# A change to a kernel

A Trainium2 kernel in raw Bass. Each change is traced through the code before it is run; then its result is given, and at the end why.

## The inputs

The reference program's inputs, by name, type and shape:

~~~text
x: float32 [4, 512, 512]
ctx_1024: float32 [4, 512, 256]
mask_BxS2_bf1: bool [4, 512]
L0_attn_Wq_w: float32 [512, 512]
L0_attn_Wq_b: float32 [512]
L0_attn_Wk_w: float32 [32, 512]
L0_attn_Wk_b: float32 [32]
L0_attn_Wv_w: float32 [32, 512]
L0_attn_Wv_b: float32 [32]
L0_xattn_Wq: float32 [128, 256]
L0_xattn_bq: float32 [128]
L0_xattn_Wk: float32 [128, 256]
L0_xattn_bk: float32 [128]
L0_ffn_gate_up_packed: int32 [2816, 64]
L0_ffn_gate_up_scales: float16 [4, 2816]
L0_ffn_down_packed: int32 [512, 176]
L0_ffn_down_scales: float16 [11, 512]
L1_attn_Wqkv_w: float32 [1536, 512]
L1_attn_Wqkv_b: float32 [1536]
L1_attn_out_w: float32 [512, 512]
L1_attn_out_b: float32 [512]
L1_xattn_Wq: float32 [512, 2048]
L1_xattn_Wk: float32 [256, 1024]
L1_xattn_Wv: float32 [256, 1024]
L1_xattn_Wo: float32 [2048, 512]
L1_ffn_Wr: float32 [32, 512]
L1_ffn_U: float32 [32, 512, 16]
L1_ffn_V: float32 [32, 16, 512]
L1_ffn_attr: float32 [32, 32]
L1_ffn_Wa: float32 [1, 32]
~~~

## The kernel

This version passes the check below. Parts that the changes do not touch are left out, as marked.

~~~python
from contextlib import ExitStack
import concourse.bass as bass
from concourse import mybir
P = 128
F32 = mybir.dt.float32
F32R = mybir.dt.float32r
BF16 = mybir.dt.bfloat16
F16 = mybir.dt.float16
I32 = mybir.dt.int32
U32 = mybir.dt.uint32
U8 = mybir.dt.uint8
ALU = mybir.AluOpType
ACT = mybir.ActivationFunctionType
AX = mybir.AxisListType
B, S, D = 4, 512, 512
QT = S // P
T = B * QT
KC = D // P
TOK = B * S
NH, HD = 16, 32
C = 256
CC = C // P
class State:
# ... lines 24 to 35 left out
    def sems(self, *names):
        return [self.sem(n) for n in names]
def tensors(nc, stack):
    def sb(name, shape, dt):
        return stack.enter_context(nc.sbuf_tensor(name, shape, dt))
    def ps(name, shape, dt=F32):
        return stack.enter_context(nc.psum_tensor(name, shape, dt))
    return sb, ps
def reached(eng, sem, count):
    if not (isinstance(count, int) and count <= 0):
        eng.wait_ge(sem, count)
def setup(st, x_in):
    nc = st.nc
    x_loaded, zeroed, made = st.sems("x_loaded", "ident_zeroed", "ident_made")
# ... lines 50 to 64 left out
class Preparation:
    def __init__(self, st, loads, jobs, fills):
        self.st, self.loads, self.jobs, self.fills, self.banks = st, loads, jobs, fills, []
        self.loaded, self.filled, self.turned, self.hi_done, self.lo_done = st.sems(
            "w_loaded", "w_filled", "w_turned", "w_hi", "w_lo")
# ... lines 70 to 77 left out
    def turn(self, pe, j):
        sources, hi, lo = self.jobs[j]
        bank = self.banks[j % len(self.banks)]
        if j == 0:
            pe.wait_ge(self.loaded, 16 * len(self.loads))
        if j >= len(self.banks):
            pe.wait_ge(self.lo_done, j - len(self.banks) + 1)
        at = 0
        for s in sources:
            rows, cols = s.shape
            last = pe.transpose(bank[0:cols, at:at + rows], s, self.st.ident[0:rows, 0:rows])
            at += rows
        last.then_inc(self.turned, 1)
# ... lines 91 to 99 left out
    def take_hi(self, act, j):
        v, hi, lo = self.view(j)
        if j == 0 and self.fills:
            act.wait_ge(self.filled, len(self.fills))
        act.wait_ge(self.turned, j + 1)
        act.activation(hi, v, ACT.Copy).then_inc(self.hi_done, 1)
    def take_lo(self, dve, j):
        v, hi, lo = self.view(j)
        if j == 0 and self.fills:
            dve.wait_ge(self.filled, len(self.fills))
        dve.wait_ge(self.hi_done, j + 1)
        dve.tensor_tensor(lo, v, hi.bitcast(F32), ALU.subtract).then_inc(self.lo_done, 1)
# ... lines 112 to 132 left out
def norm_to_features(st, name, loads=(), jobs=(), fills=()):
    nc = st.nc
    R = 4
    var_ready, std_ready, chain, xn_ready, turned, hi_done, bank_free = st.sems(
        "var_ready", "std_ready", "norm_chain", "xn_ready", "x_turned", "xT_hi_done", "x_bank_free")
    prep = Preparation(st, loads, jobs, fills)
    with ExitStack() as stack:
        sb, ps = tensors(nc, stack)
# ... lines 141 to 145 left out
        with nc.Block() as block:
# ... lines 147 to 155 left out
            def _(dve):
# ... lines 157 to 160 left out
                def normalise(t):
                    if t >= R:
                        dve.wait_ge(bank_free, t - R + 1)
                    dve.tensor_scalar(xn[t % R][:], st.x[:, t, :], mv[:, 3, t:t + 1], mv[:, 4, t:t + 1], ALU.mult,
                                      ALU.add).then_inc(xn_ready, 1)
# ... lines 166 to 194 left out
def project(st, name, wT_hi, wT_lo, bias, kinds, q_dram, k_dram, v, vh):
# ... lines 196 to 206 left out
    with ExitStack() as stack:
        sb, ps = tensors(nc, stack)
# ... lines 209 to 213 left out
        with nc.Block() as block:
            @block.tensor
            def _(pe):
                pe.sem_inc(v_turned, 2)
# ... lines 218 to 242 left out
            def _(act):
                act.sem_inc(vT_ready, 2)
# ... lines 245 to 257 left out
            def _(dve):
                dve.sem_inc(lo_done, NQK)
                dve.sem_inc(v_read, 1)
# ... lines 261 to 275 left out
            def _(sp):
                for s in range(2):
                    sp.sem_inc(stored[s], 32)
                with sp.Fori(0, B) as b:
                    for f in range(NQK):
# ... lines 281 to 283 left out
                        for part, tile in enumerate((hi, lo)):
                            sp.dma_start(dram[part, f0 * P:f0 * P + n, bass.ds(b * S, S)], tile[f % 2][0:n, :].bitcast(F32))\
                                .then_inc(stored[f % 2], 16)
                for s in range(2):
                    sp.wait_ge(stored[s], 32 * (B * in_slot[s] + 1))
def attend(st, name, q_dram, k_dram, v, per_head, out):
    nc = st.nc
# ... lines 291 to 326 stand in the diff
            with eng.Fori(1, N // R - 1) as j:
                for s in range(R):
# ... lines 329 to 334 stand in the diff
                def load(i, s):
                    b, h = i // NH, i % NH
                    cols, rows = bass.ds(b * S, S), bass.ds(h * HD, HD)
                    krows = rows if per_head else slice(0, HD)
                    sp.dma_start(qs[s][0:HD, :].bitcast(F32), q_dram[0, rows, cols]).then_inc(loaded[s], 16)
                    sp.dma_start(qs[s][HD:3 * HD, :].bitcast(F32), q_dram[:, rows, cols]).then_inc(loaded[s], 16)
                    sp.dma_start(ks[s][0:2 * HD, :].bitcast(F32), k_dram[:, krows, cols]).then_inc(loaded[s], 16)
                    sp.dma_start(ks[s][2 * HD:3 * HD, :].bitcast(F32), k_dram[0, krows, cols]).then_inc(loaded[s], 16)
                for s in range(R):
                    load(s, s)
                with sp.Fori(1, N // R) as j:
                    for s in range(R):
                        i = R * j + s
                        sp.wait_ge(scored, 2 * (i - R + 1))
                        load(i, s)
            @block.tensor
            def _(pe):
                def maxes(i, s, half):
                    if half == 0:
                        pe.wait_ge(loaded[s], 64 // R * (i - s) + 64)
                    pe.wait_ge(max_read, 2 * i + half + 1)
                    for q in range(2):
                        c = (2 * half + q) * P
# ... lines 358 to 368 stand in the diff
                    pe.wait_ge(exp_done, 2 * i + half + 1)
                    for kt in (2 * half, 2 * half + 1):
# ... lines 371 to 563 stand in the diff
    nc = st.nc
    kinds = ["q"] * KC + ["k", "v"]
    q_dram = nc.dram_tensor("l0_q", (2, D, TOK), F32).ap()
    k_dram = nc.dram_tensor("l0_k", (2, HD, TOK), F32).ap()
    with ExitStack() as outer:
        sb, _ = tensors(nc, outer)
# ... lines 570 to 575 stand in the diff
            with ExitStack() as loading:
                sb, _ = tensors(nc, loading)
                wq = sb("l0_wq", [P, KC, D], F32)
                wkv = sb("l0_wkv", [HD, 2, D], F32)
                loads = [(wq[:], Wq_w.rearrange("(f p) d -> p f d", p=P)),
                         (wkv[:, 0, :], Wk_w), (wkv[:, 1, :], Wv_w),
                         (bias[:, 0:KC], Wq_b.rearrange("(f p) -> p f", p=P)),
                         (bias[0:HD, KC:KC + 1], column(Wk_b)), (bias[0:HD, KC + 1:KC + 2], column(Wv_b))]
                jobs = [([wq[:, f, c * P:(c + 1) * P] for f in range(KC)],
                         wT_hi[:, c, 0:D], wT_lo[:, c, 0:D]) for c in range(KC)]
                jobs += [([wkv[:, n, c * P:(c + 1) * P]], wT_hi[:, c, D + n * P:D + n * P + HD],
                          wT_lo[:, c, D + n * P:D + n * P + HD]) for c in range(KC) for n in range(2)]
# ... lines 588 to 591 left out
def load_context(st, ctx_in, ctxT_hi, ctxT_lo, more_loads, more_jobs, name):
    with ExitStack() as stack:
        sb, _ = tensors(st.nc, stack)
# ... lines 595 to 598 left out
                for b in range(B) for c in range(CC)]
        norm_to_features(st, name, loads, jobs + more_jobs)
def feature_attention(st, ctx_in, Wq, bq, Wk, bk):
    nc = st.nc
# ... lines 603 to 608 stand in the diff
        wT_lo = sb("fa_wT_lo", [P, CC, 2 * P], F32R)
        bias = sb("fa_bias", [P, 2], F32)
        with ExitStack() as loading:
# ... lines 612 to 622 left out
        rden = sb("fa_rden", [P, QT], F32)
# ... lines 624 to 627 left out
        turn = [ps(f"fa_turn{n}", [P, 512]) for n in range(2)]
        worked, work_read, hi_done, scored, nmax_ready, exp_done, rden_done, prob_ready, turned, att_hi, turn_read = \
            st.sems("worked", "work_read", "hi_done", "scored", "nmax_ready", "exp_done", "rden_done", "prob_ready",
# ... lines 631 to 635 left out
        with nc.Block() as block:
            @block.tensor
            def _(pe):
# ... lines 639 to 649 left out
                def energies(b):
                    pe.wait_ge(work_read, qk_use(b, 1) + 1)
                    for q in range(QT):
# ... lines 653 to 655 left out
                        last.then_inc(scored, 1)
                def turn_attention(b):
                    pe.wait_ge(prob_ready, b + 1)
                    for k in range(QT):
# ... lines 660 to 664 left out
                        last.then_inc(turned, 1)
                def mix(b, t):
# ... lines 667 to 686 left out
            def _(act):
# ... lines 688 to 698 left out
                for b in range(B):
                    for k in range(QT):
                        act.wait_ge(turned, QT * b + k + 1)
                        act.activation(attT_hi[:, k, :], turn[k % 2][:], ACT.Copy).then_inc(att_hi, 1)
# ... lines 703 to 706 left out
            def _(dve):
                def take_qk(b):
                    for n in range(2):
                        dve.wait_ge(hi_done, 2 * b + n + 1)
                        dve.scalar_tensor_tensor(lo[n][:], work[n][:], bias[:, n:n + 1], hi[n][:].bitcast(F32),
                                                 ALU.add, ALU.subtract).then_inc(work_read, 1)
                def maxima(b):
                    if b:
                        dve.wait_ge(exp_done, QT * b)
                    for q in range(QT):
                        dve.wait_ge(scored, QT * b + q + 1)
                        dve.tensor_reduce(nmax[:, q:q + 1], energy[:, q, :], AX.X, ALU.max, negate=True)\
                            .then_inc(nmax_ready, 1)
                def normalise(b):
                    dve.wait_ge(exp_done, QT * b + QT)
                    if b:
                        dve.wait_ge(prob_ready, b)
                    dve.reciprocal(rden[:], den[:]).then_inc(rden_done, 1)
                    dve.wait_ge(rden_done, b + 1)
                    for q in range(QT):
                        last = dve.tensor_scalar(prob[:, q, :], prob[:, q, :], rden[:, q:q + 1], None, ALU.mult)
                    last.then_inc(prob_ready, 1)
# ... lines 729 to 735 left out
                for b in range(B):
                    for k in range(QT):
                        dve.wait_ge(att_hi, QT * b + k + 1)
                        dve.tensor_tensor(attT_lo[:, k, :], turn[k % 2][:], attT_hi[:, k, :].bitcast(F32),
                                          ALU.subtract).then_inc(turn_read, 1)
# ... lines 741 to 748 left out
def turn_scales(nc, st, scale, gate_up_scales, down_scales, weights):
    NC = scale.shape[2]
    with ExitStack() as stack:
        sb, ps = tensors(nc, stack)
# ... lines 753 to 758 left out
        s32_ready, s_turned = st.sems("s32_ready", "s_turned")
        with nc.Block() as block:
# ... lines 761 to 771 left out
            def _(dve):
# ... lines 773 to 777 left out
                for row, by in enumerate((4.0, -1.0)):
                    dve.tensor_scalar(scale[:, row, :, 0:2, :], gu, by, None, ALU.mult)
                    dve.tensor_scalar(scale[:, row, :, 2, :], dn, by, None, ALU.mult)
def packed_ffn(st, gate_up_packed, gate_up_scales, down_packed, down_scales):
    nc = st.nc
    I = gate_up_packed.shape[0] // 2
    NC = I // P
    WORDS = D // 8
# ... lines 786 to 791 stand in the diff
        csc = sb("ffn_csc", [P, 2, 3 * KC], F32)
        turn_scales(nc, st, scale, gate_up_scales, down_scales,
                    [(packed[:], gate_up_packed.rearrange("(f p) w -> p f w", p=P)),
# ... lines 795 to 808 left out
        turn = [ps(f"ffn_turn{s}", [P, 512]) for s in range(2)]
# ... lines 810 to 812 left out
        mag_in, mag_ready, sgn_ready, csc_ready, f_ready, scaled, w_ready, turned, w_hi, turn_read = st.sems(
            "mag_in", "mag_ready", "sgn_ready", "csc_ready", "f_ready", "scaled", "w_ready", "turned",
            "w_hi", "turn_read")
        gu_done, silu_done, h_ready, h_hi_done, h_lo_done, y_done, y_read, y_zero, sq_done, ms_ready, rms_ready = \
            st.sems("gu_done", "silu_done", "h_ready", "h_hi_done", "h_lo_done", "y_done", "y_read", "y_zero",
# ... lines 818 to 824 left out
        with nc.Block() as block:
# ... lines 826 to 829 left out
            def _(pe):
                def turn_weights(c, n):
# ... lines 832 to 836 left out
                    last.then_inc(turned, 1)
# ... lines 838 to 892 left out
            def _(act):
                act.sem_inc(silu_done, 2)
                def scale_weights(c):
                    act.wait_ge(csc_ready, c + 1)
                    act.wait_ge(f_ready, c + 1)
                    for n in range(3):
                        for k in range(KC):
                            col = n * KC + k
                            last = act.activation(w32[:, n, k * P:(k + 1) * P], w32[:, n, k * P:(k + 1) * P],
                                                  ACT.Identity, bias=csc[:, 1, col:col + 1],
                                                  scale=csc[:, 0, col:col + 1])
                    last.then_inc(scaled, 1)
                def take_hi(c, s, n):
                    act.wait_ge(turned, 3 * c + n + 1)
                    dst = dn_hi[s][:] if n == 2 else gu_hi[s][:, n, :, :].rearrange("p k f -> p (k f)")
                    act.activation(dst, turn[n % 2][:], ACT.Copy).then_inc(w_hi, 1)
# ... lines 909 to 946 left out
            def _(dve):
# ... lines 948 to 970 left out
                def values(c):
# ... lines 972 to 987 left out
                def take_lo(c, s, n):
                    dve.wait_ge(w_hi, 3 * c + n + 1)
                    hi, lo = (dn_hi[s][:], dn_lo[s][:]) if n == 2 else \
                        (x[s][:, n, :, :].rearrange("p k f -> p (k f)") for x in (gu_hi, gu_lo))
                    dve.tensor_tensor(lo, turn[n % 2][:], hi.bitcast(F32), ALU.subtract).then_inc(turn_read, 1)
                def hidden(c, b, part):
                    u = B * c + b
                    if part == 0:
                        dve.wait_ge(silu_done, u + 3)
                        dve.wait_ge(gu_done, 2 * u + 2)
                        dve.tensor_tensor(h32[b % 2][:], u_bank[b % 2][:], sl[b % 2][:], ALU.mult).then_inc(h_ready, 1)
# ... lines 999 to 1054 left out
                dve.tensor_scalar(ss[:, 1, :], ss[:, 0, :], 1.0 / D, 1e-6, ALU.mult, ALU.add).then_inc(ms_ready, 1)
                dve.wait_ge(rms_ready, 1)
                dve.reciprocal(ss[:, 3, :], ss[:, 2, :]).then_inc(ms_ready, 1)
                dve.wait_ge(ms_ready, 2)
# ... lines 1059 to 1061 left out
def turn_tile(eng_pe, bank, source, ident):
    for c in range(KC):
        last = eng_pe.transpose(bank[:, c * P:(c + 1) * P], source[:, c * P:(c + 1) * P], ident)
    return last
def layer1_attention(st, Wqkv_w, Wqkv_b, out_w, out_b):
    nc = st.nc
    kinds = ["q"] * KC + ["k"] * KC + ["v"] * KC
    q_dram = nc.dram_tensor("l1_q", (2, D, TOK), F32).ap()
    k_dram = nc.dram_tensor("l1_k", (2, D, TOK), F32).ap()
    with ExitStack() as outer:
        sb, _ = tensors(nc, outer)
        v = sb("l1_v", [P, T, NH, HD], F32)
        ow_hi = sb("l1_ow_hi", [P, KC, D], F32R)
        ow_lo = sb("l1_ow_lo", [P, KC, D], F32R)
# ... lines 1076 to 1081 stand in the diff
            raw = v[:].rearrange("p t h d -> p (t h d)").rearrange("p (f d) -> p f d", d=D)
            sources = [Wqkv_w[n * D:(n + 1) * D, :] for n in range(3)] + [out_w]
            loads = [(raw[:, n * KC:(n + 1) * KC, :], w.rearrange("(f p) d -> p f d", p=P))
                     for n, w in enumerate(sources)]
            loads.append((bias[:], Wqkv_b.rearrange("(f p) -> p f", p=P)))
            loads.append((out_bias[:], out_b.rearrange("(a d) -> a d", a=1).to_broadcast([P, D])))
            parts = [[w[:, :, n * D:(n + 1) * D] for w in (wT_hi, wT_lo)] for n in range(3)] + [(ow_hi, ow_lo)]
            jobs = [([raw[:, n * KC + f, c * P:(c + 1) * P] for f in range(KC)], hi[:, c, :], lo[:, c, :])
                    for n, (hi, lo) in enumerate(parts) for c in range(KC)]
            norm_to_features(st, "l1a", loads, jobs)
            project(st, "l1p", wT_hi, wT_lo, bias, kinds, q_dram, k_dram, v, P // HD)
# ... lines 1093 to 1095 left out
def sb_tensor(nc, stack, name, shape, dt=F32):
    return stack.enter_context(nc.sbuf_tensor(name, shape, dt))
def output_projection(st, ao, w_hi, w_lo, bias):
    nc = st.nc
    with ExitStack() as stack:
        sb, ps = tensors(nc, stack)
# ... lines 1102 to 1104 left out
        turn = [ps(f"op_turn{s}", [P, D]) for s in range(2)]
        bank = [ps(f"op_bank{s}", [P, D]) for s in range(2)]
        copied, turned, hi_done, lo_done, done, read, biased = st.sems(
            "op_copied", "op_turned", "op_hi", "op_lo", "op_done", "op_read", "op_biased")
        with nc.Block() as block:
# ... lines 1110 to 1115 left out
            def _(pe):
                def turn_a(t, s):
                    pe.wait_ge(copied, t + 1)
                    pe.wait_ge(lo_done, t + 1)
                    turn_tile(pe, turn[s], a32[s], st.ident[:]).then_inc(turned, 1)
# ... lines 1121 to 1139 left out
            def _(act):
                act.sem_inc(done, 2)
                with act.Fori(0, T // 2) as j:
                    for s in range(2):
                        t = 2 * j + s
                        act.wait_ge(turned, t + 1)
                        act.wait_ge(done, t + 1)
                        act.activation(a_hi[s][:], turn[s][:], ACT.Copy).then_inc(hi_done, 1)
            @block.vector
            def _(dve):
                dve.sem_inc(lo_done, 2)
                dve.sem_inc(read, 2)
# ... lines 1152 to 1155 left out
                def take_lo(t, s):
                    dve.wait_ge(hi_done, t + 1)
                    dve.tensor_tensor(a_lo[s][:], turn[s][:], a_hi[s][:].bitcast(F32), ALU.subtract)\
                        .then_inc(lo_done, 1)
# ... lines 1160 to 1167 left out
                with dve.Fori(0, T // 2 - 1) as j:
                    for s in range(2):
                        t = 2 * j + s
                        copy(t + 2, s)
                        take_lo(t + 1, 1 - s)
                        add(t, s)
                take_lo(T - 1, 1)
                add(T - 2, 0)
                add(T - 1, 1)
def routed_mixture(st, Wr, U, V, attr, Wa, out):
    nc = st.nc
    NS, R = Wr.shape[0], U.shape[2]
    F = NS * R
    FC = F // P
# ... lines 1182 to 1187 stand in the diff
        u_lo = sb("mix_u_lo", [P, KC, F], F32R)
        v32 = sb("mix_v32", [P, FC, D], F32)
        v_hi = sb("mix_v_hi", [P, FC, D], F32R)
        v_lo = sb("mix_v_lo", [P, FC, D], F32R)
# ... lines 1192 to 1213 left out
        first = sc
# ... lines 1215 to 1230 left out
        v_hi_done, made, scored, sc_read, sc_turned, sc_taken, chain, e_in, e_out, aw_in, aw_out, g_ready, g_turned, \
            gT_hi_done, gT_done = st.sems(
                "v_hi_done", "made", "scored", "sc_read", "sc_turned", "sc_taken", "mix_chain", "e_in", "e_out",
                "aw_in", "aw_out", "g_ready", "g_turned", "gT_hi_done", "gT_done")
        hu_done, hu_copied, spread_done, z_made, z_hi_done, z_lo_done, out_done, x_ready, stored = st.sems(
            "hu_done", "hu_copied", "spread_done", "z_made", "z_hi_done", "z_lo_done", "out_done", "x_ready",
            "stored")
        with nc.Block() as block:
            @block.gpsimd
            def _(pool):
                pool.iota(number[:, 0, :], pattern=[[1, NS]], base=0, channel_multiplier=0,
                          allow_small_or_imprecise_dtypes=True).then_inc(made, 1)
                pool.memset(spread[:], 1.0).then_inc(made, 1)
                pool.wait_ge(made, 2)
                pool.affine_select(out=spread[:], in_=spread[:], compare_op=ALU.is_ge, fill=0.0, base=0,
                                   pattern=[[1, F]], channel_multiplier=-R).then_inc(made, 1)
                pool.wait_ge(made, 3)
                pool.affine_select(out=spread[:], in_=spread[:], compare_op=ALU.is_ge, fill=0.0, base=R - 1,
                                   pattern=[[-1, F]], channel_multiplier=R).then_inc(made, 1)
                for w in (gT_hi, gT_lo):
                    pool.memset(w[:].bitcast(F32), 0.0).then_inc(made, 1)
            @block.tensor
            def _(pe):
# ... lines 1254 to 1288 left out
                def mix(b, s, q):
# ... lines 1290 to 1359 left out
            def _(dve):
# ... lines 1361 to 1369 left out
                for c in range(FC):
                    dve.wait_ge(v_hi_done, FC)
                    dve.tensor_tensor(v_lo[:, c, :], v32[:, c, :], v_hi[:, c, :].bitcast(F32), ALU.subtract)\
                        .then_inc(v_hi_done, 1)
# ... lines 1374 to 1385 left out
                dve.tensor_tensor(e[:], sc[:], top[:, :, 0:1].to_broadcast(full), ALU.subtract).then_inc(e_in, 1)
                link(dve.tensor_copy(idx_f[:], idx[:, :, 0:2]))
                dve.wait_ge(made, 6)
# ... lines 1389 to 1409 left out
                dve.tensor_tensor(g[:], g[:], over(den, 3, full), ALU.mult).then_inc(g_ready, 1)
# ... lines 1411 to 1415 left out
                def batch(b, s, first):
                    for c in range(FC):
# ... lines 1418 to 1420 left out
                        dve.tensor_tensor(z[c % 2], g_bank[c % 2][:], hu[c % 2], ALU.mult).then_inc(z_made, 1)
# ... lines 1422 to 1444 left out
def over(rows, n, shape):
    return rows[:, n, :].rearrange("p (t a) -> p t a", a=1).to_broadcast(shape)
def cross_attention(st, ctx_in, mask, Wq, Wk, Wv, Wo):
    nc = st.nc
    HX = 128
    G = Wk.shape[1] // HX
    NR = Wq.shape[1] // HX // G
    NU = G * B
    LOW = -1e30
# ... lines 1454 to 1459 stand in the diff
        mask8 = sb("xa_mask8", [P, B, S], U8)
        mask_bias = sb("xa_mask_bias", [P, S], F32)
        PIECE = KC // 2 * NR * HX
        assert PIECE == 2 * CC * HX == D
# ... lines 1464 to 1477 left out
        pT_hi = sb("xa_pT_hi", [P, QT - 1, S], F32R)
        pT_lo = sb("xa_pT_lo", [P, QT - 1, S], F32R)
# ... lines 1480 to 1485 left out
        o_bank = ps("xa_o_bank", [P, S])
        out_bank = ps("xa_out_bank", [P, D])
        mask_in, mask_ready, maximum_next, rounding_next, raw_in_0, raw_in_1, split, weighed_first = st.sems(
            "mask_in", "mask_ready", "maximum_next", "rounding_next", "raw_in_0", "raw_in_1", "split", "weighed_first")
        k_done, k_hi_done, k_lo_done, vT_done, vT_copied, v_done, v_hi_done, v_lo_done, q_done, q_hi_done, \
            q_lo_done = st.sems("k_done", "k_hi_done", "k_lo_done", "vT_done", "vT_copied", "v_done", "v_hi_done",
                                "v_lo_done", "q_done", "q_hi_done", "q_lo_done")
        scored, maxed, exp_done, clamped, inverted, turned, pT_hi_done, pT_lo_done, weighed, o_hi_done, o_lo_done, \
            out_done, added = st.sems("scored", "maxed", "exp_done", "clamped", "inverted", "turned", "pT_hi_done",
# ... lines 1495 to 1512 left out
        with nc.Block() as block:
            @block.sync
            def _(sp):
                def load(g):
                    for i, n in enumerate(STAGING):
# ... lines 1518 to 1529 left out
                        else:
                            sp.dma_start(raw[n][:], Wo[bass.ds((g * NR + i - 3) * HX, HX), :]).then_inc(raw_in[n], 16)
# ... lines 1532 to 1538 left out
            def _(pool):
                def rounded(eng, hi, raw):
                    eng.sem_inc(rounding_next, 1)
# ... lines 1542 to 1565 left out
            def _(pe):
# ... lines 1567 to 1618 left out
                def weigh(u, s, r, kt):
                    n = NR * u + r
                    pe.wait_ge(pT_lo_done, QT * n + kt + 1)
                    if kt == 0:
                        reached(pe, o_lo_done, n)
                        pe.wait_ge(v_lo_done, u + 1)
                    keys = slice(kt * HX, (kt + 1) * HX)
                    for m, (v, p_) in enumerate(((v_hi, pT_hi), (v_hi, pT_lo), (v_lo, pT_hi))):
                        last = pe.matmul(o_bank[:], v[s][:, keys], p_[:, kt % (QT - 1), :], start=(kt == 0 and m == 0),
                                         stop=(kt == QT - 1 and m == 2))
                    if kt == 0:
                        last.then_inc(weighed_first, 1)
                    if kt == QT - 1:
                        last.then_inc(weighed, 1)
# ... lines 1633 to 1780 left out
            def _(dve):
                def take_lo(hi_done, count, lo, bank, hi, lo_done):
                    dve.wait_ge(hi_done, count)
                    dve.tensor_tensor(lo, bank, hi.bitcast(F32), ALU.subtract).then_inc(lo_done, 1)
# ... lines 1785 to 1876 left out
        st = State(nc, ctx)
# ... lines 1878 to 1902 left out
~~~

## The check

Each version is built for the chip and then run in the instruction-level simulator with its race detector on. The run must end, and the outputs must be finite and agree with the reference within bounds. A version can fail by a data race, a semaphore race, a deadlock, NaN or inf, wrong values, a read of memory that it has not written, or a refusal by the build. The simulator fills memory that was never written with NaN and refuses most reads of bytes that still belong to an earlier tile. The race detector takes semaphore waits and drains, with what follows from them, as order. Queue order serves between TensorE's matmuls and transposes, except in the row-tile case below; on another engine it does not order a compute instruction's write after an earlier compute instruction's read, whatever the distance. It also counts as data races, when nothing orders them, two engines on one PSUM bank and 32-partition quadrant, reads included; two matmuls from different row tiles of one tiling mode into one bank and quadrant; and two Pool instructions in which different Q7 cores both read or both write the same 16 partitions, the cores being counted from each operand's start partition. A wait on an engine's compute instruction covers its earlier compute instructions. Most reads of SBUF or PSUM bytes last written under another tensor's name are refused, padding included.

## Change 1, to the kernel above

~~~diff
--- before.py
+++ after.py
@@ -291,36 +291,31 @@
     N = B * NH
     scale = HD ** -0.5
     STK = 3 * HD
-    maxed, max_read, mrow_in, mrow_turned, mrow_ready, scored, exp_done, weighed, o_read = st.sems(
-        "maxed", "max_read", "mrow_in", "mrow_turned", "mrow_ready", "scored", "exp_done", "weighed", "o_read")
-    turned, oT_ready = st.sems("turned", "oT_ready")
-    max_hi_done, rden_done, on_done, made, v_staged, v_hi_done, split_next, pT_hi_done, pT_lo_done, cleared, \
-        last_lo_done, ks_made, vs_cleared, vs_made = st.sems(
-        "max_hi_done", "rden_done", "on_done", "made", "v_staged", "v_hi_done", "split_next", "pT_hi_done",
-        "pT_lo_done", "cleared", "last_lo_done", "ks_made", "vs_cleared", "vs_made")
     R = 4
+    W = 2 * HD
+    maxed, max_read, ms_ready, mrow_turned, mrow_ready, scored, exp_done, weighed, oT_ready, turned, o_read = st.sems(
+        "maxed", "max_read", "ms_ready", "mrow_turned", "mrow_ready", "scored", "exp_done", "weighed", "oT_ready",
+        "turned", "o_read")
+    max_hi_done, rden_done, on_done, ks_made, vs_cleared, vs_made, v_staged, oT_cleared = st.sems(
+        "max_hi_done", "rden_done", "on_done", "ks_made", "vs_cleared", "vs_made", "v_staged", "oT_cleared")
     loaded = st.sems(*(f"qk_loaded_{s}" for s in range(R)))
     add = out is st.x
     with ExitStack() as stack:
         sb, ps = tensors(nc, stack)
-        qs, ks = ([st.xT_hi[:, row, s * S:(s + 1) * S] for s in range(R)] for row in (2, 3))
-        pT_hi, pT_lo = ([w[:, s, :].rearrange("p (k q) -> p k q", k=QT) for s in range(2)]
-                        for w in (st.xT_hi, st.xT_lo))
-        pT = [sb(f"{name}_pT{s}", [P, QT, S], F32) for s in range(2)]
+        qs, ks = ([sb(f"{name}_{side}{s}", [P, S], F32R) for s in range(R)] for side in "qk")
+        pT = [sb(f"{name}_pT{s}", [P, QT, S], F32) for s in range(R)]
         mx = sb(f"{name}_mx", [P, QT, 1], F32)
-        ms = sb(f"{name}_ms", [P, QT, P], F32R)
-        rden = sb(f"{name}_rden", [P, QT, 1], F32)
+        ms = [sb(f"{name}_ms{s}", [P, QT, 2], F32R) for s in range(2)]
+        rden = sb(f"{name}_rden", [P, QT, 2, 1], F32)
         warm = sb(f"{name}_warm", [P, 1], F32)
-        on = sb(f"{name}_on", [P, QT, HD], F32)
-        vs = [sb(f"{name}_vs{s}", [P, QT, P], F32R) for s in range(2)]
-        OUTS = 2 * HD + 1
-        fold = sb(f"{name}_fold", [OUTS, HD + 1], F32)
+        on = sb(f"{name}_on", [P, QT, 2, HD], F32)
+        vs = [sb(f"{name}_vs{s}", [P, QT, 2, W], F32) for s in range(2)]
+        oT = sb(f"{name}_oT", [P, S], F32)
         max_bank = ps(f"{name}_max_bank", [P, 2, S])
         score_bank = ps(f"{name}_score_bank", [P, QT, S])
-        o_bank = ps(f"{name}_o_bank", [P, 512])
+        o_bank = ps(f"{name}_o_bank", [P, S])
         m_bank = ps(f"{name}_m_bank", [P, QT, P])
-        oT = sb(f"{name}_oT", [OUTS, S], F32)
-        o4 = o_bank[:, 0:QT * (HD + 1)].rearrange("p (q d) -> p q d", q=QT)
+        o4 = o_bank[:].rearrange("p (q n d) -> p q n d", q=QT, n=2)
         def rounds(eng, body):
             for s in range(R):
                 body(s, s)
@@ -329,6 +324,10 @@
                     body(R * j + s, s)
             for s in range(R):
                 body(N - R + s, s)
+        def early(i, n):
+            return isinstance(i, int) and i < n
+        def late(i, n):
+            return isinstance(i, int) and i >= N - n
         with nc.Block() as block:
             @block.sync
             def _(sp):
@@ -358,11 +357,11 @@
                         last = pe.matmul(max_bank[:, q, :], qs[s][0:STK, c:c + P], ks[s][0:STK, :],
                                          start=True, stop=True)
                     last.then_inc(maxed, 1)
-                def max_rows(i):
-                    pe.wait_ge(mrow_in, i + 1)
+                def max_rows(i, s):
+                    pe.wait_ge(ms_ready, i + 1)
                     pe.wait_ge(mrow_ready, i + 1)
                     for q in range(QT):
-                        last = pe.matmul(m_bank[:, q, :], ms[:, q, :], st.ident_r[:], start=True, stop=True)
+                        last = pe.matmul(m_bank[0:2, q, :], ms[s % 2][:, q, :], st.ident_r[:], start=True, stop=True)
                     last.then_inc(mrow_turned, 1)
                 def scores(i, s, half):
                     pe.wait_ge(mrow_ready, i + 2)
@@ -371,193 +370,170 @@
                         last = pe.matmul(score_bank[:, kt, :], ks[s][0:STK + 2, kt * P:(kt + 1) * P],
                                          qs[s][0:STK + 2, :], start=True, stop=True)
                     last.then_inc(scored, 1)
-                def weigh(i, s, half):
-                    if half == 0:
-                        pe.wait_ge(v_staged, i + 1)
-                        pe.wait_ge(o_read, i + 1)
-                    pe.wait_ge(pT_lo_done, 2 * i + half + 5)
-                    if half:
-                        pe.wait_ge(last_lo_done, i + 3)
-                    for kt in (2 * half, 2 * half + 1):
-                        for m, part in enumerate((pT_hi, pT_lo)):
-                            last = pe.matmul(o_bank[:], vs[s % 2][:, kt, :], part[s % 2][:, kt, :],
-                                             start=(kt == 0 and m == 0), stop=(kt == QT - 1 and m == 1))
-                    if half:
+                def weigh(i, s, kt):
+                    if kt == 0:
+                        pe.wait_ge(v_staged, i // 2 + 1)
+                        pe.wait_ge(o_read, i // 2 + 1)
+                        pe.wait_ge(exp_done, 2 * i + 6)
+                    for n in range(2):
+                        last = pe.matmul(o_bank[W * n:W * n + W, :], vs[s // 2][:, kt, n, :], pT[s + n][:, kt, :],
+                                         start=(kt == 0), stop=(kt == QT - 1))
+                    if kt == QT - 1:
                         last.then_inc(weighed, 1)
                 def turn(i):
-                    pe.wait_ge(oT_ready, i + 1)
+                    pe.wait_ge(oT_ready, i // 2 + 1)
                     for q in range(QT):
-                        last = pe.matmul(o4[:, q, :], oT[:, q * P:(q + 1) * P], fold[:],
-                                         start=True, stop=True)
+                        last = pe.transpose(o_bank[:, q * P:(q + 1) * P], oT[:, q * P:(q + 1) * P], st.ident[:])
                     last.then_inc(turned, 1)
                 def step(i, s):
-                    first, final = isinstance(i, int) and i == 0, isinstance(i, int) and i == N - 1
+                    ahead = not late(i, 2)
                     scores(i, s, 0)
                     scores(i, s, 1)
-                    if not final:
-                        maxes(i + 1, (s + 1) % R, 1)
-                    if not first:
-                        weigh(i - 1, s - 1, 0)
-                        weigh(i - 1, s - 1, 1)
-                    if not (isinstance(i, int) and i >= N - 2):
-                        maxes(i + 2, (s + 2) % R, 0)
-                    if not final:
-                        max_rows(i + 1)
-                    if not first:
-                        turn(i - 1)
+                    if s % 2 == 0:
+                        if not early(i, 4):
+                            turn(i - 4)
+                        if ahead:
+                            maxes(i + 2, (s + 2) % R, 0)
+                        if not late(i, 1):
+                            max_rows(i + 1, (s + 1) % R)
+                        if not early(i, 2):
+                            weigh(i - 2, (s - 2) % R, 0)
+                            weigh(i - 2, (s - 2) % R, 1)
+                        if ahead:
+                            maxes(i + 2, (s + 2) % R, 1)
+                    else:
+                        if ahead:
+                            maxes(i + 2, (s + 2) % R, 0)
+                        if not early(i, 2):
+                            weigh(i - 3, (s - 3) % R, 2)
+                        if not late(i, 1):
+                            max_rows(i + 1, (s + 1) % R)
+                        if not early(i, 2):
+                            weigh(i - 3, (s - 3) % R, 3)
+                        if ahead:
+                            maxes(i + 2, (s + 2) % R, 1)
                 pe.sem_inc(mrow_turned, 1)
-                pe.sem_inc(weighed, 2)
-                maxes(0, 0, 0)
-                maxes(0, 0, 1)
-                pe.wait_ge(made, 1)
+                for i in range(2):
+                    maxes(i, i, 0)
+                    maxes(i, i, 1)
                 pe.wait_ge(ks_made, 1)
-                max_rows(0)
-                maxes(1, 1, 0)
+                max_rows(0, 0)
                 rounds(pe, step)
-                weigh(N - 1, 1, 0)
-                weigh(N - 1, 1, 1)
-                turn(N - 1)
+                turn(N - 4)
+                for kt in range(QT):
+                    weigh(N - 2, R - 2, kt)
+                turn(N - 2)
             @block.gpsimd
             def _(pool):
-                pool.sem_inc(last_lo_done, 2)
+                pool.memset(oT[:], 0.0).then_inc(oT_cleared, 1)
                 for s in range(R):
                     last = pool.memset(ks[s][STK:STK + 2, :].bitcast(F32), 1.0)
                 last.then_inc(ks_made, 1)
-                pool.wait_ge(ks_made, 1)
                 for w in vs:
-                    last = pool.memset(w[:].bitcast(F32), 0.0)
+                    last = pool.memset(w[:], 0.0)
                 last.then_inc(vs_cleared, 1)
                 pool.wait_ge(vs_cleared, 1)
                 for w in vs:
-                    last = pool.memset(w[:, :, 2 * HD:OUTS].bitcast(F32), 1.0)
+                    last = pool.memset(w[:, :, :, HD:HD + 1], 1.0)
                 last.then_inc(vs_made, 1)
                 pool.wait_ge(vs_made, 1)
-                with pool.Fori(0, N // 2) as j:
+                pool.sem_inc(weighed, 2)
+                with pool.Fori(0, N // 4) as j:
                     for s in range(2):
-                        i = 2 * j + s
-                        pool.wait_ge(weighed, i + 1)
-                        values = v[:, bass.ds(i // NH * QT, QT), i % NH if per_head else 0, :]
-                        pool.tensor_copy(vs[s][:, :, 0:HD], values).then_inc(v_hi_done, 1)
-                        pool.wait_ge(v_hi_done, i + 1)
-                        pool.sem_inc(split_next, 1)
-                        pool.tensor_tensor(vs[s][:, :, HD:2 * HD], values, vs[s][:, :, 0:HD].bitcast(F32),
-                                           ALU.subtract).then_inc(v_staged, 1)
-                        pool.wait_ge(pT_hi_done, 2 * i + 2)
-                        pool.tensor_tensor(pT_lo[s][:, QT - 1, :], pT[s][:, QT - 1, :],
-                                           pT_hi[s][:, QT - 1, :].bitcast(F32), ALU.subtract)\
-                            .then_inc(last_lo_done, 1)
+                        p = 2 * j + s
+                        b, h = p // (NH // 2), p % (NH // 2) * 2
+                        pool.wait_ge(weighed, p + 1)
+                        for n in range(2):
+                            values = v[:, bass.ds(b * QT, QT), bass.ds(h + n, 1) if per_head else slice(0, 1), :]
+                            last = pool.tensor_copy(vs[s][:, :, n:n + 1, 0:HD], values)
+                        last.then_inc(v_staged, 1)
             @block.scalar
             def _(act):
                 act.sem_inc(exp_done, 2)
                 act.sem_inc(mrow_ready, 1)
                 def rows(i, s):
                     act.wait_ge(mrow_turned, i + 2)
-                    act.activation(qs[s][STK:STK + 2, :], m_bank[STK:STK + 2, :, :].rearrange("p q c -> p (q c)"),
+                    act.activation(qs[s][STK:STK + 2, :], m_bank[0:2, :, :].rearrange("p q c -> p (q c)"),
                                    ACT.Copy).then_inc(mrow_ready, 1)
                 def take_oT(i):
-                    act.wait_ge(weighed, i + 3)
-                    act.activation(oT[:], o_bank[0:OUTS, :], ACT.Copy).then_inc(oT_ready, 1)
+                    act.wait_ge(weighed, i // 2 + 3)
+                    act.activation(oT[:], o_bank[:], ACT.Copy).then_inc(oT_ready, 1)
                 def step(i, s):
-                    def take_hi(half):
-                        tiles = slice(2 * half, 2 * half + 2)
-                        act.wait_ge(exp_done, 2 * i + half + 3)
-                        act.wait_ge(weighed, i + 1)
-                        act.activation(pT_hi[s % 2][:, tiles, :], pT[s % 2][:, tiles, :], ACT.Copy)\
-                            .then_inc(pT_hi_done, 1)
+                    if s % 2 == 0 and not early(i, 4):
+                        take_oT(i - 4)
                     for half in range(2):
                         tiles = slice(2 * half, 2 * half + 2)
                         act.wait_ge(scored, 2 * i + half + 1)
-                        act.wait_ge(pT_lo_done, 2 * i + half + 1)
-                        if half:
-                            act.wait_ge(last_lo_done, i + 1)
-                        act.activation(pT[s % 2][:, tiles, :], score_bank[:, tiles, :], ACT.Exp, scale=scale)\
+                        act.wait_ge(weighed, i // 2 + 1)
+                        act.activation(pT[s][:, tiles, :], score_bank[:, tiles, :], ACT.Exp, scale=scale)\
                             .then_inc(exp_done, 1)
-                    take_hi(0)
-                    if not isinstance(i, int) or i >= 1:
-                        take_oT(i - 1)
-                    if not isinstance(i, int) or i < N - 1:
+                    if not late(i, 1):
                         rows(i + 1, (s + 1) % R)
-                    take_hi(1)
                 act.activation(warm[:], st.ident[:, 0:1], ACT.Exp)
+                act.wait_ge(oT_cleared, 1)
                 rows(0, 0)
                 rounds(act, step)
-                take_oT(N - 1)
+                take_oT(N - 4)
+                take_oT(N - 2)
             @block.vector
             def _(dve):
                 def reduce(i, half):
                     if half == 0:
-                        reached(dve, mrow_in, i)
+                        reached(dve, ms_ready, i)
                     dve.wait_ge(maxed, 2 * i + half + 1)
                     dve.tensor_reduce(mx[:, 2 * half:2 * half + 2, 0], max_bank[:], AX.X, ALU.max)\
                         .then_inc(max_read, 1)
-                def split_max(i):
+                def split_max(i, s):
                     dve.wait_ge(max_read, 2 * i + 3)
-                    dve.wait_ge(mrow_turned, i + 1)
-                    dve.tensor_scalar(ms[:, :, STK:STK + 1], mx[:], -1.0, None, ALU.mult).then_inc(max_hi_done, 1)
+                    reached(dve, mrow_turned, i)
+                    dve.tensor_scalar(ms[s % 2][:, :, 0:1], mx[:], -1.0, None, ALU.mult).then_inc(max_hi_done, 1)
                     dve.wait_ge(max_hi_done, i + 1)
-                    dve.scalar_tensor_tensor(ms[:, :, STK + 1:STK + 2], mx[:], -1.0,
-                                             ms[:, :, STK:STK + 1].bitcast(F32), ALU.mult, ALU.subtract)\
-                        .then_inc(mrow_in, 1)
-                def invert(i):
-                    dve.wait_ge(turned, i + 1)
-                    dve.reciprocal(rden[:], o4[:, :, HD:HD + 1]).then_inc(rden_done, 1)
+                    dve.scalar_tensor_tensor(ms[s % 2][:, :, 1:2], mx[:], -1.0, ms[s % 2][:, :, 0:1].bitcast(F32),
+                                             ALU.mult, ALU.subtract).then_inc(ms_ready, 1)
                 def dest(i):
-                    return out[:, bass.ds(i // NH * QT, QT), bass.ds(i % NH * HD, HD)]
+                    return out[:, bass.ds(i // NH * QT, QT), bass.ds(i % NH * HD, 2 * HD)]\
+                        .rearrange("p q (n d) -> p q n d", n=2)
                 def normalise(i):
-                    dve.wait_ge(rden_done, i + 1)
-                    dve.tensor_tensor(on[:] if add else dest(i), o4[:, :, 0:HD], rden[:].to_broadcast([P, QT, HD]),
-                                      ALU.mult).then_inc(o_read, 1)
+                    pair = i // 2
+                    dve.wait_ge(turned, pair + 1)
+                    dve.reciprocal(rden[:], o4[:, :, :, HD:HD + 1]).then_inc(rden_done, 1)
+                    dve.wait_ge(rden_done, pair + 1)
+                    if add:
+                        reached(dve, on_done, pair)
+                    dve.tensor_tensor(on[:] if add else dest(i), o4[:, :, :, 0:HD],
+                                      rden[:].to_broadcast([P, QT, 2, HD]), ALU.mult).then_inc(o_read, 1)
                 def add_out(i):
                     if add:
-                        dve.wait_ge(o_read, i + 2)
+                        dve.wait_ge(o_read, i // 2 + 2)
                         dve.tensor_tensor(dest(i), dest(i), on[:], ALU.add).then_inc(on_done, 1)
-                def take_lo(i, s, half):
-                    tiles = slice(2, 3) if half else slice(0, 2)
-                    dve.wait_ge(pT_hi_done, 2 * i + half + 1)
-                    dve.tensor_tensor(pT_lo[s % 2][:, tiles, :], pT[s % 2][:, tiles, :],
-                                      pT_hi[s % 2][:, tiles, :].bitcast(F32), ALU.subtract).then_inc(pT_lo_done, 1)
                 def step(i, s):
-                    first, final = isinstance(i, int) and i == 0, isinstance(i, int) and i == N - 1
-                    earlier = not (isinstance(i, int) and i < 2)
-                    if not final:
-                        reduce(i + 1, 0)
-                    if earlier:
-                        invert(i - 2)
-                        normalise(i - 2)
-                    if not first:
-                        take_lo(i - 1, s - 1, 1)
-                    if earlier:
-                        add_out(i - 2)
-                    if not final:
-                        reduce(i + 1, 1)
-                        split_max(i + 1)
-                    take_lo(i, s, 0)
-                dve.sem_inc(pT_lo_done, 4)
+                    if s % 2 == 0 and not early(i, 4):
+                        normalise(i - 4)
+                    if not late(i, 2):
+                        reduce(i + 2, 0)
+                    if s % 2 == 0 and not early(i, 4):
+                        add_out(i - 4)
+                    if not late(i, 2):
+                        reduce(i + 2, 1)
+                        split_max(i + 2, s)
                 dve.sem_inc(max_read, 1)
                 dve.sem_inc(o_read, 1)
-                dve.memset(ms[:].bitcast(F32), 0.0)
-                dve.memset(fold[:], 0.0).then_inc(cleared, 1)
-                dve.wait_ge(cleared, 1)
-                dve.tensor_copy(fold[0:HD, 0:HD], st.ident[0:HD, 0:HD])
-                dve.tensor_copy(fold[HD:2 * HD, 0:HD], st.ident[HD:2 * HD, HD:2 * HD])
-                dve.tensor_copy(fold[2 * HD:OUTS, HD:HD + 1], st.ident[2 * HD:OUTS, 2 * HD:OUTS]).then_inc(made, 1)
-                reduce(0, 0)
-                reduce(0, 1)
-                split_max(0)
+                for i in range(2):
+                    reduce(i, 0)
+                    reduce(i, 1)
+                    split_max(i, i)
                 rounds(dve, step)
-                for i in (N - 2, N - 1):
-                    invert(i)
+                for i in (N - 4, N - 2):
                     normalise(i)
                     add_out(i)
-                    if i == N - 2:
-                        take_lo(N - 1, 1, 1)
 def persistent(st):
     sb, _ = tensors(st.nc, st.ctx)
     st.x = sb("x_res", [P, T, D], F32)
     st.ident = sb("ident", [P, P], F32)
     st.ident_r = sb("ident_r", [P, P], F32R)
-    st.xT_hi = sb("xT_hi", [P, KC, TOK], F32R)
-    st.xT_lo = sb("xT_lo", [P, KC, TOK], F32R)
+def features(st, stack, name):
+    st.xT_hi = sb_tensor(st.nc, stack, f"{name}_xT_hi", [P, KC, TOK], F32R)
+    st.xT_lo = sb_tensor(st.nc, stack, f"{name}_xT_lo", [P, KC, TOK], F32R)
 def column(v):
     return v.rearrange("(p a) -> p a", a=1)
 def layer0_attention(st, Wq_w, Wq_b, Wk_w, Wk_b, Wv_w, Wv_b):
@@ -570,6 +546,7 @@
         v = sb("l0_v", [P, T, 1, HD], F32)
         with ExitStack() as stack:
             sb, _ = tensors(nc, stack)
+            features(st, stack, "l0")
             wT_hi = sb("l0_wT_hi", [P, KC, len(kinds) * P], F32R)
             wT_lo = sb("l0_wT_lo", [P, KC, len(kinds) * P], F32R)
             bias = sb("l0_bias", [P, len(kinds)], F32)
@@ -603,6 +580,7 @@
     assert S == D
     with ExitStack() as stack:
         sb, ps = tensors(nc, stack)
+        features(st, stack, "fa")
         ctxT_hi = sb("fa_ctxT_hi", [P, CC, TOK], F32R)
         ctxT_lo = sb("fa_ctxT_lo", [P, CC, TOK], F32R)
         wT_hi = sb("fa_wT_hi", [P, CC, 2 * P], F32R)
@@ -786,6 +764,7 @@
     MAG, SIGN, BASE = 7 << 22, 1 << 31, 124 << 23
     with ExitStack() as stack:
         sb, ps = tensors(nc, stack)
+        features(st, stack, "ffn")
         packed = sb("ffn_packed", [P, 2 * NC, WORDS], I32)
         dpacked = sb("ffn_dpacked", [P, KC, I // 8], I32)
         scale = sb("ffn_scale", [P, 2, NC, 3, KC], F32)
@@ -1076,6 +1055,7 @@
         out_bias = sb("l1_out_bias", [P, D], F32)
         with ExitStack() as stack:
             sb, _ = tensors(nc, stack)
+            features(st, stack, "l1")
             wT_hi = sb("l1_wT_hi", [P, KC, 3 * D], F32R)
             wT_lo = sb("l1_wT_lo", [P, KC, 3 * D], F32R)
             bias = sb("l1_bias", [P, 3 * KC], F32)
@@ -1182,6 +1162,7 @@
     AD = attr.shape[1]
     with ExitStack() as stack:
         sb, ps = tensors(nc, stack)
+        features(st, stack, "mix")
         wr_hi = sb("mix_wr_hi", [P, KC, P], F32R)
         wr_lo = sb("mix_wr_lo", [P, KC, P], F32R)
         u_hi = sb("mix_u_hi", [P, KC, F], F32R)
@@ -1454,6 +1435,7 @@
     scale = HX ** -0.5
     with ExitStack() as stack:
         sb, ps = tensors(nc, stack)
+        features(st, stack, "xa")
         ctxT_hi = sb("xa_ctxT_hi", [P, CC, TOK], F32R)
         ctxT_lo = sb("xa_ctxT_lo", [P, CC, TOK], F32R)
         load_context(st, ctx_in, ctxT_hi, ctxT_lo, [], [], "xa_prep")
~~~

### Trace

1. Hunks in order.
- attend header: semaphores regrouped; `qs`, `ks` become own tensors [P,S] F32R, four each; `pT` four F32 slots; `ms` two slots [P,QT,2]; `rden`, `on` gain a pair axis; `vs` [P,QT,2,64] F32; `oT` [P,S]; `fold`, `pT_hi`, `pT_lo` removed; `o4` views `o_bank` as (q, n, 64).
- Helpers `early`, `late`.
- `max_rows` writes `m_bank[0:2]` from `ms[s%2]`.
- `weigh` works on head pairs into `o_bank[0:64]` and `[64:128]`; `turn` is a transpose; PE step reordered; Pool stages `vs`, clears `oT`, seeds `weighed`; ACT drops `take_hi`; DVE drops `take_lo`, `invert` merged.
- `xT_hi`, `xT_lo` move from `persistent` to `features`, called in six layers.

2. Writers under the new names. `qs[s][0:96]` and `ks[s][0:96]` come from the four loads; `qs[s][96:98]` from `rows`; `ks[s][96:98]` from the Pool memset, met by `pe.wait_ge(ks_made, 1)` before the first `scores`. `ms` columns 0 and 1 are both written in `split_max`. `vs` is fully memset; `oT` fully written by `take_oT`. `o_bank` partitions 0..127 are covered by n=0,1. The uses of `st.xT` in the other layers are in lines left out.

3. Seeds and signs. N=64. Seeds: `mrow_turned` 1, `exp_done` 2, `mrow_ready` 1, `max_read` 1, `o_read` 1, `weighed` 2, now from Pool after `vs_made`. In `rounds`, int trips are i=0..3 and 60..63, so `early(i,4)` covers all of the first round; looped i starts at 4, and i-4, i-3 stay non-negative. `reached(dve, mrow_turned, i)` at looped i is a plain wait.

4. PE order: prologue maxes(0), maxes(1), max_rows(0). Step 0: scores(0), maxes(2,0), max_rows(1), maxes(2,1). Step 2: scores(2), maxes(4,0), max_rows(3), weigh(0,kt 0,1), maxes(4,1). Step 3: scores(3), maxes(5,0), weigh(0,2), max_rows(4), weigh(0,3), maxes(5,1). Step 4: scores(4), turn(0), maxes(6,0), max_rows(5), weigh(2,0..1), maxes(6,1). maxes(4) in step 2 needs `loaded[0]` ≥ 16·4+64=128; SP issues load(4) after `scored ≥ 2`, which step 0 gave. `maxed` and `max_read` count in head order, two per head, as before.

5. Can PE and ACT block each other? ACT step 4: take_oT(0) waits `weighed ≥ 3`, given at the end of weigh(0,3) in PE step 3. Exp of head 4 waits `scored ≥ 9`, `weighed ≥ 3`. PE scores(4) waits `mrow_ready ≥ 6`: seed plus rows 0..4; rows(4) in ACT step 3 waits `mrow_turned ≥ 6`, max_rows(4), PE step 3. turn(0) waits `oT_ready ≥ 1`, first in ACT step 4. weigh(0,0) waits `exp_done ≥ 6`, heads 0 and 1 done. The chain advances.

6. PE against DVE. DVE step 4 opens with normalise(0), waiting `turned ≥ 1`; turn(0) precedes maxes(6,0) on PE. maxes(6,0) waits `max_read ≥ 13` (reduces of heads 0..5, DVE step 3). max_rows(5) waits `ms_ready ≥ 6`, DVE step 3. weigh(2,0) waits `o_read ≥ 2`, normalise(0). maxes(6,1) waits `max_read ≥ 14`, reduce(6,0), after maxes(6,0). split_max(6) waits `mrow_turned ≥ 6`, max_rows(4), the last reader of `ms[0]`. split_max(2) waits ≥ 2, max_rows(0). No cycle, and the `ms` slot reuse is ordered by that line.

7. Tail. Steps 60, 62 turn 56, 58. Steps 62, 63 weigh pair 30 (head 60). After the loop PE runs turn(60), weigh(62) needing `v_staged ≥ 32`, `o_read ≥ 32` (normalise(60), pair 30, gives 32), `exp_done ≥ 130` = 2+128, then turn(62) with `oT_ready ≥ 32`. take_oT(62) waits `weighed ≥ 34` = 2+32. Pool stages 32 pairs; p=31 waits `weighed ≥ 32`. Counts meet exactly.

8. `o_bank` cycle. weigh writes; take_oT reads after `weighed`; turn overwrites after `oT_ready`; both DVE reads follow `turned`; the next weigh waits `o_read`, whose increment on the product covers the earlier reciprocal. The two n matmuls are different column tiles on partitions 0..63 and 64..127, same row tile; the Trainium skill (PSUM — Partial Sum Buffer) permits different column tiles in one bank, and each `start` clears bits only in its own quadrants. Between weigh kt 1 and kt 2 only other banks are written.

9. Is `oT` overwritten while turn still reads it? take_oT(2) waits `weighed ≥ 4`, the increment of weigh(2,3) in PE step 5, which follows turn(0) of step 4 on PE; that wait covers it. The memset of `oT` is met by `act.wait_ge(oT_cleared, 1)`.

10. `pT` reuse. Exp of head i writes `pT[i%4]`, last read by the pair of head i-4, pair i//2-2, complete at `weighed = i//2+1`. `act.wait_ge(weighed, i // 2 + 1)` matches. `vs[s]` for pair p was read by pair p-2, complete at p+1: `pool.wait_ge(weighed, p + 1)`. PE slot `s // 2`: head 2 gives 1, Pool p=1 gives 1.

11. `qs` rows 96:98 and `m_bank`. rows(i+1) overwrites after scores(i-3); it waits on max_rows(i+1), later on PE. max_rows(i) waits `mrow_ready ≥ i+1`, rows(i-1) finished reading `m_bank`. load(i) waits `scored` for head i-4, whose maxes came earlier on PE.

12. DVE neighbours. reduce(i,0) waits `ms_ready ≥ i`, the last `mx` read of head i-1. The reciprocal rewrites `rden`, read by the previous product; `turned ≥ pair+1` follows turn(pair), after weigh(pair), which waited on that product's `o_read`. `on` rewritten after `reached(dve, on_done, pair)`; add_out waits `o_read ≥ pair+2`. `dest` columns of head 14: 448..512, in bounds.

13. Semaphores with two incrementers. `weighed`: Pool's seed of 2, then PE. PE's first increment needs `v_staged ≥ 1`, after the seed on Pool, so the values are unambiguous. Whether `pool.sem_inc` follows the memsets matters only to ACT, which never touches `vs`.

14. Pool neighbours. The dropped `pool.wait_ge(ks_made, 1)` separated writes to `ks` from those to `vs`. The check counts two Pool instructions in which different cores write the same 16 partitions, cores counted from each operand's start. `memset(oT[:])` starts at 0, so core 6 writes partitions 96..111. The next instruction, `memset(ks[s][96:98])`, starts at 96, so core 0 writes 96..97; then `memset(vs)` has core 6 on 96..111 again. Neither pair has a wait between: the `oT` memset increments `oT_cleared`, on which only ACT waits, and the wait on `ks_made` is gone from Pool. The rule is stated by partitions, not bytes, and the removed wait has no other purpose, since `ks` and `vs` are different tensors. The Trainium skill (GPSIMD Engine Reference) says consecutive Pool instructions do not synchronise the cores.

15. Legality and space. `weigh` uses F32 on both operands; `max_rows` has a two-column stationary F32R operand; ACT `rows` reads partitions 0..1 and writes 96..97. No printed rule refuses these. attend adds about 16 KiB for `qs`/`ks` and 16 KiB for `pT` while 64 KiB of `xT` is freed there; PSUM stays 2+4+1+1=8 banks.

16. Weighing. Counts, slots and banks close. The unordered Pool memsets on partitions 96..97 occur on every schedule, at the start of the first attend, before any value is formed. A build refusal of the narrow F32R matmul or the partition shift is possible but not shown. The forecast is a data race between Pool cores.

Verdict before the run: it fails with a data race (chance of passing: 17 in 100).

### Result

The version failed with a data race.

~~~text
RaceCondition: Serialization hazard (Pool instruction with Q7 core 6 writing SBUF partitions 96-111 then Pool instruction with Q7 core 0 writing SBUF partitions 96-111): the earlier instruction is Pool instruction #11 and engine Pool is only synchronized with Pool instructions through #10 when the current instruction issues; two Q7 cores both reading, or both writing, the same 16 SBUF partitions at the same time can corrupt data and hang the Pool engine (seen on trn2 hardware). Make the Pool engine wait for the earlier instruction's completion before it issues the current one.
Earlier instruction:
I-1402 :  PL Memset out=[dt.float32@l0s_oT_set:[[512, 128], [1, 512]]] mode=Const constant=0  update:S[oT_cleared_42]++1
Current instruction:
I-1403 :  PL Memset out=[dt.float32@l0s_k0_set+49152:[[512, 2], [1, 512]]] mode=Const constant=1065353216 
~~~

## Trying a fix

Step 14 found it: #11 is `memset(oT[:])`, with core 6 on partitions 96-111, and the current instruction is the first `ks` memset, with core 0 there. Pool needs waits on `oT_cleared` and on `ks_made`, because `memset(w[:], 0.0)` repeats the slip.

~~~diff
--- before.py
+++ after.py
@@ -427,7 +427,9 @@
             def _(pool):
                 pool.memset(oT[:], 0.0).then_inc(oT_cleared, 1)
+                pool.wait_ge(oT_cleared, 1)
                 for s in range(R):
                     last = pool.memset(ks[s][STK:STK + 2, :].bitcast(F32), 1.0)
                 last.then_inc(ks_made, 1)
+                pool.wait_ge(ks_made, 1)
                 for w in vs:
                     last = pool.memset(w[:], 0.0)
~~~

Both changes of core on partitions 96-111 now have a completion wait between them; all four `ks` memsets use core 0 and the `vs` work keeps one core per partition group. The waits count increments Pool has already issued, so no deadlock or change of count follows. The remaining risk is a fault that stopping at the first attend hid, most likely in a layer whose use of the moved `xT` tensors is left out. That leaves a pass likely. Chance of passing: 80 in 100.

The patched version passed the check.

The run confirms that the two added waits suffice together and that no fault the first one hid shows in the check; the patched version was not run on a chip. The patch cures the fault with real completion waits on Pool and keeps every part of the change except the removal of `pool.wait_ge(ks_made, 1)`, which it takes back. It gives up any overlap of the `oT`, `ks` and `vs` memsets across Pool cores. Neither wait was tested alone.

## Why change 1 failed

The deciding rule comes from the check's description and the message: two Q7 cores may not write the same 16 partitions unordered, and the cores are counted from each operand's start partition. The tensors may differ, since the rule goes by partitions.

Before the change the `ks` memsets were the first Pool writes of the block, and `pool.wait_ge(ks_made, 1)` stood between them and the `vs` memsets.

The trace in hindsight. The forecast was right, and step 14 decided it. Its second pair, `ks` against `vs`, is not in the message, and no run had the first wait without the second. Step 2 left the `st.xT` uses to unprinted lines, and step 15 rested on "No printed rule refuses these". The patched version differs from the failing one by two waits alone, so its pass settles the build doubt of step 16 and, in the simulator, the counts of steps 4 to 13.

To carry over. When a Pool instruction is added or a Pool self-wait is removed, compare the start partitions of the Pool operands that no wait separates, writes with writes and reads with reads, even in different tensors. Where they differ and the 16-partition groups overlap, look for a Pool drain or a Pool wait, before the later instruction, that covers the earlier one: such as a wait on its own semaphore, or on that of a Pool compute instruction issued after it.
